# A change to a kernel

A Trainium2 kernel in Tile for eight cores. Each change is traced through the code before it is run; then its result is given, and at the end why.

## The kernel

This version passes the check below. Parts that the changes do not touch are left out, as marked.

~~~python
import concourse.bass as bass
import concourse.tile as tile
from concourse import mybir
from concourse.libnrt import (
    PhysicalAddress,
    get_dma_mask_from_physical,
    logical_to_physical_core_id,
)
from concourse.kernels.custom_comms.operand import DstId, remote_transfer
dt = mybir.dt
AF = mybir.ActivationFunctionType
ALU = mybir.AluOpType
AX = mybir.AxisListType
F32, F32R, BF16, F16, I32 = dt.float32, dt.float32r, dt.bfloat16, dt.float16, dt.int32
NODE = 128
CHIP = [list(range(8))]
SHIFT = 70.0
TWO22 = 1.5 * 4194304.0
def input_shard_spec():
    b = ("core_a", "core_b")
    return {
        "L0_attn_x": (b, "hbm", None),
        "L0_c": (b, None),
        "L1_c": (b, None),
    }
def phys_ids(slot):
    return [logical_to_physical_core_id(lg, slot, trn_type="TRN2") for lg in range(NODE)]
def peer_of(arm, rank_of):
    phys = phys_ids(arm.node_id_4 & 1)
    me_l = phys.index(arm.pa.phys)
    me_r = me_l % 8
    to_r = rank_of(me_r)
    pd = phys[me_l - me_r + to_r]
    mask = get_dma_mask_from_physical(arm.pa.phys, pd)
    pa = PhysicalAddress.from_phys(pd)
    return me_r, DstId(rid=pa.rid, pnc=pa.pnc), mask
def p2p(tc, name, src, dst_of, rank_of, acquire, n_from, nsend=16):
    same = phys_ids(0) == phys_ids(1)
    with tc.collective(replica_groups=CHIP, shared_outs=[acquire], sems=1, stream=name) as cc:
        for arm in tc.SwitchCoreId([mybir.EngineType.Pool], n=NODE if same else 4 * NODE):
            me, to, mask = peer_of(arm, rank_of)
            eng = [e for e in range(16) if mask >> e & 1][:nsend]
            assert len(eng) == nsend, (me, mask)
            cc.remote_dma_fused([
                remote_transfer(
                    dst_ids=[to], dma_engine_mask=sum(1 << e for e in eng),
                    remote_sem=cc.sems[0].sem, src=src, dst=dst_of(me),
                )
            ])
            if n_from(me):
                cc.wait_inc(cc.sems[0], n_from(me) * nsend, acquire=[acquire])
def kernel(tc, ins, outs):
    nc = tc.nc
    V, S, G, T = nc.vector, nc.scalar, nc.gpsimd, nc.tensor
    out = outs[0]
    xin = ins["L0_attn_x"]
    PSUM = bass.MemoryType.PSUM
    NT = 8
    cp_cm = tc.tile_pool(name="const", bufs=1)
    cp = cp_cm.__enter__()
    l0_cm = tc.tile_pool(name="l0", bufs=1)
    l0 = l0_cm.__enter__()
    with tc.high_priority():
        warm = cp.tile([1, 1], F32, name="warm")
        V.memset(warm[:], 0.0)
        S.activation(warm[:], warm[:], AF.Tanh)
        idf = cp.tile([128, 128], F32, name="idf")
        V.memset(idf[:], 1.0)
        G.affine_select(out=idf[:], in_=idf[:], pattern=[[-1, 128]], compare_op=ALU.is_equal, fill=0.0, base=0, channel_multiplier=1)
        idb = cp.tile([128, 128], BF16, name="idb")
        V.tensor_copy(out=idb[:], in_=idf[:])
    xb = l0.tile([128, NT, 256], BF16, name="xb")
    for i in range(4):
        nc.sync.dma_start(out=xb[:, 2 * i:2 * i + 2, :], in_=xin[0, 256 * i:256 * (i + 1), :].rearrange("(t p) c -> p t c", p=128))
    c2 = l0.tile([2, 2, 128], BF16, name="c2")
    nc.scalar.dma_start(out=c2[0:2, 0, :], in_=ins["L0_c"][0, :].rearrange("(k p) -> k p", p=128))
    nc.scalar.dma_start(out=c2[0:2, 1, :], in_=ins["L1_c"][0, :].rearrange("(k p) -> k p", p=128))
    wm = [l0.tile([128, 2, 1536], BF16, name=f"wm{l}", tag="wm") for l in range(1)]
    for j in range(3):
        nc.scalar.dma_start(out=wm[0][:, :, 512 * j:512 * j + 512], in_=ins["L0_wmod"][:, 512 * j:512 * j + 512].rearrange("(k p) c -> p k c", p=128))
    wqk0 = l0.tile([128, 4, 256], BF16, name="wqk0")
    nc.gpsimd.dma_start(out=wqk0[:], in_=ins["L0_attn_W_qk"][:, :].rearrange("(t p) c -> p t c", p=128))
    brow = l0.tile([1, 2, 256], BF16, name="brow")
    nc.gpsimd.dma_start(out=brow[:, 0, :], in_=ins["L0_attn_b_qk"][256:512].unsqueeze(0))
    nc.gpsimd.dma_start(out=brow[:, 1, :], in_=ins["L0_attn_lepe_b"][:].unsqueeze(0))
    win = l0.tile([128, 2, 64], BF16, name="win")
    nc.gpsimd.dma_start(out=win[:], in_=ins["L0_ffn_Win"][:, :].rearrange("(k p) m -> p k m", p=128))
    rows = l0.tile([2, 128], BF16, name="rows")
    nc.gpsimd.dma_start(out=rows[:, :], in_=ins["L0_attn_b_qk"][0:256].rearrange("(k p) -> k p", p=128))
    lw = l0.tile([128, 2, 3], BF16, name="lw")
    nc.sync.dma_start(out=lw[:], in_=ins["L0_attn_lepe_w"][:, 0, :].rearrange("(k p) t -> p k t", p=128))
    r24 = l0.tile([24, 128], BF16, name="r24")
    for i, n in enumerate(("W1", "b1", "W2")):
        nc.sync.dma_start(out=r24[8 * i:8 * i + 8, :], in_=ins[f"L0_ffn_{n}"][:, :].rearrange("(j m) h -> j (m h)", m=8))
    w1d = l0.tile([128, 16], BF16, name="w1d")
    nc.sync.dma_start(out=w1d[0:64, :], in_=ins["L0_ffn_W1"][:, :])
    nc.sync.dma_start(out=w1d[64:128, :], in_=ins["L0_ffn_W1"][:, :])
    bin2 = l0.tile([128, 1], BF16, name="bin2")
    nc.sync.dma_start(out=bin2[0:64, :], in_=ins["L0_ffn_bin_"][:].rearrange("(p o) -> p o", o=1))
    nc.sync.dma_start(out=bin2[64:128, :], in_=ins["L0_ffn_bin_"][:].rearrange("(p o) -> p o", o=1))
    woutp = l0.tile([128, 256], BF16, name="woutp")
    b2p = l0.tile([128, 1], BF16, name="b2p")
# ... lines 103 to 113 left out
    def late_loads():
        w = l0.tile([128, 2, 1536], BF16, name="wm1", tag="wm")
        nc.scalar.dma_start(out=w[:], in_=ins["L1_wmod"][:, :].rearrange("(k p) c -> p k c", p=128))
        wm.append(w)
        for n in ("q", "k", "v", "p"):
            w = l0.tile([128, 2, 256], BF16, name=f"w{n}")
# ... lines 120 to 126 left out
    for n in ("gate", "up"):
        w = cp.tile([128, 6, 256], BF16, name=f"w{n}")
        V.memset(w[:, 5, :], 0.0)
        wgu.append(w)
    wdn = cp.tile([128, 2, 704], BF16, name="wdn")
    mask8 = cp.tile([128, 8], F32, name="mask8")
# ... lines 133 to 135 left out
    ones = cp.tile([128, 128], F32, name="ones")
    V.memset(ones[:], 1.0)
    sel = cp.tile([128, 4, 32], F32, name="sel")
    V.memset(sel[:], 1.0)
    G.affine_select(out=sel[:], in_=sel[:], pattern=[[-32, 4], [0, 32]], compare_op=ALU.is_equal, fill=0.0, base=-16, channel_multiplier=1)
    nlo = cp.tile([128, 1], F32, name="nlo")
    V.memset(nlo[:], -1.0)
    G.affine_select(out=nlo[:], in_=nlo[:], pattern=[[0, 1]], compare_op=ALU.is_ge, fill=0.0, base=-64, channel_multiplier=1)
    nshift = cp.tile([128, 1], F32, name="nshift")
    V.memset(nshift[:], -SHIFT)
    par = cp.tile([128, 8, 2], F32, name="par")
# ... lines 147 to 149 left out
    fl = cp.tile([128, 2], F32, name="fl")
    pid = nc.vector.partition_id()
    V.tensor_copy(out=fl[:], in_=par[:, bass.ds(pid, 1), :].rearrange("p a b -> p (a b)"))
    def rsqrt(out_ap, var_ap, pool, n):
        v = pool.tile([128, n], F32, name="rs_v")
        y = pool.tile([128, n], F32, name="rs_y")
        t = pool.tile([128, n], F32, name="rs_t")
        V.tensor_scalar(out=v[:], in0=var_ap, scalar1=1e-5, scalar2=None, op0=ALU.add)
        V.tensor_scalar(out=y[:].bitcast(I32), in0=v[:].bitcast(I32), scalar1=1, scalar2=None, op0=ALU.logical_shift_right)
        V.tensor_scalar(out=y[:].bitcast(I32), in0=y[:].bitcast(I32), scalar1=-1.0, scalar2=float(0x5F3759DF), op0=ALU.mult, op1=ALU.add)
        V.tensor_scalar(out=v[:], in0=v[:], scalar1=-0.5, scalar2=None, op0=ALU.mult)
        for it in range(3):
            V.tensor_tensor(out=t[:], in0=y[:], in1=y[:], op=ALU.mult)
            V.tensor_tensor(out=t[:], in0=t[:], in1=v[:], op=ALU.mult)
            V.scalar_tensor_tensor(out=out_ap if it == 2 else y[:], in0=t[:], scalar=1.5, in1=y[:], op0=ALU.add, op1=ALU.mult)
    def ln_params(views, pool, P=128):
        n = len(views)
        st = pool.tile([128, n, 6], F32, name="ln_st")
        mv = pool.tile([128, n, 2], F32, name="ln_mv")
        r = pool.tile([128, n], F32, name="ln_r")
        m = pool.tile([128, n], F32, name="ln_m")
        for i, x_ in enumerate(views):
            V.bn_stats(out=st[:, i, :], in_=x_)
            V.bn_aggr(out=mv[:, i, :], in_=st[:, i, :])
        rsqrt(r[:], mv[:, :, 1], pool, n)
        V.scalar_tensor_tensor(out=m[:], in0=mv[:, :, 0], scalar=-1.0, in1=r[:], op0=ALU.mult, op1=ALU.mult)
        return r, m
    def quant(pool, x_, o_, nb, post, aux=V):
        n = nb * 16
        xv = x_.rearrange("p (b k) -> p b k", k=16)
        am = pool.tile([128, nb], F32, name=f"q_am{nb}")
        V.tensor_reduce(out=am[:], in_=xv, axis=AX.X, op=ALU.max, apply_absolute_value=True)
        V.tensor_scalar(out=am[:], in0=am[:], scalar1=1.0 / 6.0, scalar2=1e-12, op0=ALU.mult, op1=ALU.max)
        inv = pool.tile([128, nb], F32, name=f"q_inv{nb}")
        V.reciprocal(out=inv[:], in_=am[:])
        xn = pool.tile([128, n], F32, name=f"q_xn{nb}", tag="q_xn", bufs=2)
        V.tensor_scalar(out=inv[:], in0=inv[:], scalar1=1.0 - 2.0 ** -23, scalar2=None, op0=ALU.mult)
        V.tensor_tensor(out=xn[:].rearrange("p (b k) -> p b k", k=16), in0=xv, in1=inv[:].unsqueeze(2).to_broadcast([128, nb, 16]), op=ALU.mult)
        mg = pool.tile([128, n], F32, name=f"q_mg{nb}", tag="q_mg", bufs=2)
        V.tensor_scalar(out=mg[:].bitcast(I32), in0=xn[:].bitcast(I32), scalar1=0x7F800000, scalar2=None, op0=ALU.bitwise_and)
        V.tensor_scalar(out=mg[:], in0=mg[:], scalar1=1.0, scalar2=TWO22, op0=ALU.max, op1=ALU.mult)
        aux.tensor_tensor(out=xn[:], in0=xn[:], in1=mg[:], op=ALU.add)
        aux.tensor_tensor(out=xn[:], in0=xn[:], in1=mg[:], op=ALU.subtract)
        if post != 1.0:
            V.tensor_scalar(out=am[:], in0=am[:], scalar1=post, scalar2=None, op0=ALU.mult)
        aux.tensor_tensor(out=o_.rearrange("p (b k) -> p b k", k=16), in0=xn[:].rearrange("p (b k) -> p b k", k=16), in1=am[:].unsqueeze(2).to_broadcast([128, nb, 16]), op=ALU.mult)
    def signclamp(pool, ap, n):
        a = pool.tile([128, n], F32, name=f"sc{n}")
        V.tensor_scalar(out=a[:], in0=ap, scalar1=-1.0, scalar2=None, op0=ALU.mult)
        V.tensor_tensor(out=a[:], in0=a[:], in1=ap, op=ALU.max)
        V.tensor_scalar(out=a[:], in0=a[:], scalar1=0.25, scalar2=None, op0=ALU.max)
        s = pool.tile([128, n], F32, name=f"ss{n}")
        V.tensor_scalar(out=s[:], in0=ap, scalar1=0.0, scalar2=2.0, op0=ALU.is_ge, op1=ALU.mult)
        V.scalar_tensor_tensor(out=ap, in0=s[:], scalar=-1.0, in1=a[:], op0=ALU.add, op1=ALU.mult)
    xres = cp.tile([128, NT, 256], F32, name="xres")
    KT = cp.tile([128, 4, 2048], F16, name="KT")
    VT = cp.tile([128, 16, 16, 17], F32, name="VT")
    G.memset(VT[:, :, :, 16:17], 1.0)
    modB = [(l0, cp)[l].tile([128, 6, 256], F32, name=f"modB{l}") for l in range(2)]
    WqP = l0.tile([128, 2, 16, 2, 16], BF16, name="WqP")
    WkP = l0.tile([128, 2, 16, 2, 16], BF16, name="WkP")
    WvT = l0.tile([128, 2, 256], BF16, name="WvT")
    WpT = cp.tile([128, 4, 256], F32, name="WpT")
    QA = cp.tile([128, 4, 1024], F16, name="QA")
    QB = cp.tile([128, 4, 1024], F16, name="QB")
    nlor = cp.tile([128, 1], F32, name="nlor")
    V.tensor_reduce(out=nlor[:], in_=idf[:].rearrange("p (r u d) -> p r u d", u=2, d=16)[:, :, 1, :], axis=AX.XY, op=ALU.add, negate=True)
    w2_cm = tc.tile_pool(name="wk", bufs=2)
    wk = w2_cm.__enter__()
    ps_cm = tc.tile_pool(name="ps", bufs=2, space=PSUM)
    ps = ps_cm.__enter__()
    modC = []
    def modulation(l):
        pc = ps.tile([128, 512], F32, name="pA")
        pcb = pc[:].bitcast(BF16)
        T.transpose(pcb[:, 0:2], c2[0:2, l, :], idb[0:2, 0:2])
        sc = wk.tile([128, 2], F32, name="sc")
        V.tensor_copy(out=sc[:], in_=pcb[:, 0:2])
        th = wk.tile([128, 2], F32, name="th")
        S.activation(th[:], sc[:], AF.Tanh, scale=0.5)
        V.tensor_scalar(out=th[:], in0=th[:], scalar1=1.0, scalar2=0.5, op0=ALU.add, op1=ALU.mult)
        V.tensor_tensor(out=sc[:], in0=sc[:], in1=th[:], op=ALU.mult)
        hl = wk.tile([128, 2, 2], BF16, name="hl")
        V.tensor_copy(out=hl[:, 0, :], in_=sc[:])
        V.tensor_tensor(out=hl[:, 1, :], in0=sc[:], in1=hl[:, 0, :], op=ALU.subtract)
        rep = wk.tile([128, 2, 2, 128], BF16, name="rep")
        V.tensor_copy(out=rep[:], in_=hl[:].unsqueeze(3).to_broadcast([128, 2, 2, 128]))
        for j in range(3):
            pm = ps.tile([128, 512], F32, name="pA")
# ... lines 239 to 248 left out
        mc = cp.tile([128, 6, 2], F32, name=f"modC{l}")
        pm = ps.tile([128, 512], F32, name="pA")
# ... lines 251 to 253 left out
        V.tensor_copy(out=mc[:].rearrange("p a b -> p (a b)"), in_=pm[:, 0:12])
        modC.append(mc)
    SA, CA, GA, SB, CB, GB = range(6)
    with tc.high_priority():
        modulation(0)
    def wtrans(dst_fn, src, nt, eng=None):
        for t in range(nt):
            for k in range(2):
                pw = ps.tile([128, 512], F32, name="pA")
                pwb = pw[:].bitcast(BF16)
                T.transpose(pwb[:, 0:128], src[:, t, 128 * k:128 * k + 128], idb[:])
                dst_fn(k, t, pwb[:, 0:128])
    WqkT = l0.tile([128, 2, 512], F32R, name="WqkT")
    wtrans(lambda k, t, p: V.tensor_copy(out=WqkT[:, k, 128 * t:128 * t + 128], in_=p), wqk0, 4)
    colC = cp.tile([128, 40], F32, name="colC")
    pr = ps.tile([128, 512], F32, name="pA")
    prb = pr[:].bitcast(BF16)
    T.transpose(prb[:, 0:2], rows[:], idb[0:2, 0:2])
    V.tensor_copy(out=colC[:, 0:2], in_=prb[:, 0:2])
    onesb = l0.tile([1, 128], BF16, name="onesb")
    V.memset(onesb[:], 1.0)
    onesr = l0.tile([1, 128], F32R, name="onesr")
    V.tensor_copy(out=onesr[:], in_=ones[0:1, :])
    lrow = l0.tile([1, 256], F32R, name="lrow")
    V.tensor_tensor(out=lrow[:], in0=brow[:, 1, :], in1=modB[0][0:1, GA, :], op=ALU.mult)
    lwf = l0.tile([128, 2, 3], F32, name="lwf")
    V.tensor_tensor(out=lwf[:], in0=lw[:], in1=modC[0][:, GA, :].unsqueeze(2).to_broadcast([128, 2, 3]), op=ALU.mult)
    cdg = l0.tile([128, 2, 3, 256], F32R, name="cdg")
# ... lines 282 to 285 left out
    hT = l0.tile([128, 2, 1026], F32R, name="hT")
    xnr = l0.tile([128, NT, 2, 130], F32, name="xnr")
    V.memset(xnr[:, :, :, 128:130], 1.0)
    r0, m0 = ln_params([xb[:, t, :] for t in range(NT)], wk)
    for t in range(NT):
        V.tensor_scalar(out=xnr[:, t, :, 0:128], in0=xb[:, t, :].rearrange("p (k c) -> p k c", k=2), scalar1=r0[:, t:t + 1], scalar2=m0[:, t:t + 1], op0=ALU.mult, op1=ALU.add)
    def to_chan(dst, src_of, t4, mc, sh, sc_, off):
        for k in range(2):
            pt = ps.tile([128, 512], F32, name="pA")
            for j in range(4):
                T.transpose(pt[:, 128 * j:128 * j + 128], src_of(4 * t4 + j, k), idf[:])
            last = S.activation(dst[:, k, off + 512 * t4:off + 512 * t4 + 512], pt[:], AF.Identity, scale=mc[:, sc_, k:k + 1], bias=mc[:, sh, k:k + 1])
    for t4 in range(2):
        to_chan(hT, lambda t, k: xnr[:, t, k, 0:128], t4, modC[0], SA, CA, 1)
    late_loads()
    kv_ps = [ps.tile([128, 512], F32, name=f"pkv{k}", bufs=1) for k in range(2)]
    for t in range(NT):
        pk = ps.tile([128, 512], F32, name="pA")
# ... lines 304 to 306 left out
        e = wk.tile([128, 256], F32, name="ke", tag="au2")
        em = wk.tile([128, 256], F32, name="kem", tag="au")
        V.tensor_scalar(out=em[:], in0=pk[:, 0:256], scalar1=0.0, scalar2=None, op0=ALU.min)
        S.activation(e[:], em[:], AF.Exp)
        kf = wk.tile([128, 256], F32, name="kf")
        V.scalar_tensor_tensor(out=kf[:], in0=pk[:, 0:256], scalar=0.0, in1=e[:], op0=ALU.max, op1=ALU.add)
        for k in range(2):
            T.matmul(kv_ps[k][:, 0:130], kf[:, 128 * k:128 * k + 128], xnr[:, t, k, :], start=(t == 0), stop=(t == NT - 1))
    snd = l0.tile([128, 2, 132], F32, name="snd")
    for k in range(2):
        V.tensor_copy(out=snd[:, k, 0:130], in_=kv_ps[k][:, 0:130])
        V.tensor_copy(out=snd[:, k, 130:131], in_=hT[:, k, 1024:1025].bitcast(F32))
        V.tensor_copy(out=snd[:, k, 131:132], in_=hT[:, k, 1:2].bitcast(F32))
    rcv = cp.tile([128, 2, 132], F32, name="rcv")
    V.memset(rcv[:], 0.0)
    p2p(tc, "kv", snd[:].rearrange("p a b -> p (a b)"), lambda me: rcv[:].rearrange("p a b -> p (a b)"), lambda r: r ^ 1, rcv[:].rearrange("p a b -> p (a b)"), lambda me: 1)
    qT = l0.tile([128, 2, 1024], F32R, name="qT")
    for t4 in range(2):
        for m in range(2):
            pq = ps.tile([128, 512], F32, name="pA")
            for k in range(2):
                T.matmul(pq[:], WqkT[:, k, 128 * m:128 * m + 128], hT[:, k, 1 + 512 * t4:513 + 512 * t4], start=(k == 0), stop=(k == 1))
            em = wk.tile([128, 512], F32, name="qem", bufs=2)
            V.tensor_scalar(out=em[:], in0=pq[:], scalar1=colC[:, m:m + 1], scalar2=0.0, op0=ALU.add, op1=ALU.min)
            e = wk.tile([128, 512], F32, name="qe", bufs=2)
            S.activation(e[:], em[:], AF.Exp)
            r = wk.tile([128, 512], F32, name="qr", bufs=2)
            V.tensor_scalar(out=r[:], in0=pq[:], scalar1=colC[:, m:m + 1], scalar2=0.0, op0=ALU.add, op1=ALU.max)
            V.tensor_tensor(out=qT[:, m, 512 * t4:512 * t4 + 512], in0=r[:], in1=e[:], op=ALU.add)
    pr = ps.tile([128, 512], F32, name="pA")
    prb = pr[:].bitcast(BF16)
    T.transpose(prb[:, 0:24], r24[:], idb[0:24, 0:24])
    V.tensor_copy(out=colC[:, 16:40], in_=prb[:, 0:24])
    winD = l0.tile([128, 2, 2, 64], F32, name="winD")
    V.tensor_copy(out=winD[:], in_=win[:].unsqueeze(2).to_broadcast([128, 2, 2, 64]))
    m64 = wk.tile([128, 64], F32, name="m64")
    V.tensor_tensor(out=m64[:], in0=idf[:, 0:64], in1=idf[:, 64:128], op=ALU.add)
    Wex = l0.tile([128, 64, 16], F32R, name="Wex")
    V.tensor_tensor(out=Wex[:], in0=m64[:].unsqueeze(2).to_broadcast([128, 64, 16]), in1=w1d[:].unsqueeze(1).to_broadcast([128, 64, 16]), op=ALU.mult)
    Wct = l0.tile([128, 8, 32], F32, name="Wct")
# ... lines 347 to 349 left out
        V.tensor_scalar(out=Wct[:, j, o:o + 8], in0=mask8[:], scalar1=colC[:, 32 + j:33 + j], scalar2=None, op0=ALU.mult)
    binf = l0.tile([128, 1], F32, name="binf")
    V.tensor_copy(out=binf[:], in_=bin2[:])
    b2f = l0.tile([128, 1], F32, name="b2f")
    V.tensor_copy(out=b2f[:], in_=b2p[:])
    WoG = l0.tile([128, 256], F32, name="WoG")
    V.tensor_tensor(out=WoG[:], in0=woutp[:], in1=modB[0][:, GB, :], op=ALU.mult)
    modulation(1)
    def dup(w):
        def f(k, t, p):
            V.tensor_copy(out=w[:, k, 8 * t:8 * t + 8, :, :], in_=p.rearrange("p (r d) -> p r d", d=16).unsqueeze(2).to_broadcast([128, 8, 2, 16]))
        return f
# ... lines 362 to 364 left out
    wpp = l0.tile([128, 2, 16, 32], BF16, name="wpp")
# ... lines 366 to 368 left out
        V.tensor_copy(out=wpp[:, t, :, 0:16], in_=wl1["p"][:, t, :].rearrange("p (r d) -> p r d", d=16))
    for t in range(2):
        for g in range(4):
            pw = ps.tile([128, 512], F32, name="pA")
            pwb = pw[:].bitcast(BF16)
            T.transpose(pwb[:, 0:128], wpp[:, t, 4 * g:4 * g + 4, :].rearrange("p a b -> p (a b)"), idb[:])
            V.tensor_tensor(out=WpT[:, g, 128 * t:128 * t + 128], in0=pwb[:, 0:128], in1=modB[1][:, GA, 128 * t:128 * t + 128], op=ALU.mult)
    kvs = l0.tile([128, 2, 130], F32, name="kvs")
    V.tensor_tensor(out=kvs[:], in0=snd[:, :, 0:130], in1=rcv[:, :, 0:130], op=ALU.add)
    for k in range(2):
        V.tensor_scalar(out=hT[:, k, 0:1], in0=rcv[:, k, 130:131], scalar1=fl[:, 0:1], scalar2=None, op0=ALU.mult)
        V.tensor_scalar(out=hT[:, k, 1025:1026], in0=rcv[:, k, 131:132], scalar1=fl[:, 1:2], scalar2=None, op0=ALU.mult)
    kvb = l0.tile([128, 2, 272], F32R, name="kvb")
    G.memset(kvb[:].bitcast(F32).rearrange("p a b -> p (a b)"), 0.0)
    for k in range(2):
        cs = slice(128 * k, 128 * k + 128)
        u = wk.tile([128, 128], F32, name="kvu")
        V.tensor_tensor(out=u[:], in0=kvs[:, k, 0:128], in1=modB[0][:, CA, cs], op=ALU.mult)
        u2 = wk.tile([128, 128], F32, name="kvu2")
        V.scalar_tensor_tensor(out=u2[:], in0=modB[0][:, SA, cs], scalar=kvs[:, k, 128:129], in1=u[:], op0=ALU.mult, op1=ALU.add)
        V.scalar_tensor_tensor(out=u[:], in0=u2[:], scalar=1.0 / 2048.0, in1=modB[0][:, GA, cs], op0=ALU.mult, op1=ALU.mult)
        V.tensor_tensor(out=kvb[:, k, cs].rearrange("p (a b) -> p a b", b=16), in0=u[:].rearrange("p (a b) -> p a b", b=16), in1=mask8[:].unsqueeze(2).to_broadcast([128, 8, 16]), op=ALU.mult)
        V.tensor_scalar(out=kvb[:, k, 256 + 8 * k:264 + 8 * k], in0=mask8[:], scalar1=kvs[:, k, 128:129], scalar2=1.0 / 2048.0, op0=ALU.mult, op1=ALU.mult)
    def l0_attn(t):
        pn = ps.tile([128, 512], F32, name="pA")
        pe = ps.tile([128, 512], F32, name="pB", bufs=3)
# ... lines 395 to 400 left out
        zr = wk.tile([128, 16], F32, name="zr")
        V.tensor_scalar(out=zr[:], in0=pn[:, 256:272], scalar1=1e-6, scalar2=None, op0=ALU.add)
        V.reciprocal(out=zr[:], in_=zr[:])
        u = wk.tile([128, 256], F32, name="au")
        V.tensor_tensor(out=u[:].rearrange("p (h d) -> p h d", d=16), in0=pn[:, 0:256].rearrange("p (h d) -> p h d", d=16), in1=zr[:].unsqueeze(2).to_broadcast([128, 16, 16]), op=ALU.mult)
        u2 = wk.tile([128, 256], F32, name="au2")
        V.tensor_tensor(out=u2[:], in0=xb[:, t, :], in1=pe[:, 0:256], op=ALU.add)
        (G if t < 4 else V).tensor_tensor(out=xres[:, t, :], in0=u[:], in1=u2[:], op=ALU.add)
    def norm_tiles(dstt, views, pool):
        r, m = ln_params(views, pool)
        for i, x_ in enumerate(views):
            V.tensor_scalar(out=dstt[:, i, 0:256], in0=x_, scalar1=r[:, i:i + 1], scalar2=m[:, i:i + 1], op0=ALU.mult, op1=ALU.add)
    fT = l0.tile([128, 2, 1024], F32, name="fT", tag="xnr")
    def norm4(t4):
        xn = wk.tile([128, 4, 256], F32, name="xn4", bufs=2)
        norm_tiles(xn, [xres[:, 4 * t4 + j, :] for j in range(4)], wk)
        return lambda t, k: xn[:, t % 4, 128 * k:128 * k + 128]
    def l0_ffn(t4):
        p_s = ps.tile([128, 512], F32, name="pA")
        for k in range(2):
            T.matmul(p_s[:], winD[:, k, :, :].rearrange("p a b -> p (a b)"), fT[:, k, 512 * t4:512 * t4 + 512], start=(k == 0), stop=(k == 1))
        s2 = wk.tile([128, 512], F32, name="s2", tag="qem", bufs=2)
        V.tensor_scalar(out=s2[:], in0=p_s[:], scalar1=binf[:, 0:1], scalar2=None, op0=ALU.add)
        shi = wk.tile([128, 512], F32R, name="shi", tag="qe", bufs=2)
        V.tensor_copy(out=shi[:], in_=s2[:])
        shl = wk.tile([128, 512], F32R, name="shl", tag="qr", bufs=2)
        V.scalar_tensor_tensor(out=shl[:], in0=shi[:].bitcast(F32), scalar=nlo[:, 0:1], in1=s2[:], op0=ALU.mult, op1=ALU.add)
        pg = ps.tile([128, 512], F32, name=f"pkv{t4}", bufs=1)
        hid = []
        for ji, j in enumerate((0, 2, 4, 6, 1, 3, 5, 7)):
            px = ps.tile([128, 512], F32, name="pB", bufs=3)
            T.matmul(px[:], Wex[:, 8 * j:8 * j + 8, :].rearrange("p a b -> p (a b)"), shl[:], start=True, stop=True)
            hd = wk.tile([128, 512], F32, name="hid", bufs=4)
            if ji % 2 == 0:
                S.activation(hd[:], px[:], AF.Relu, bias=colC[:, 24 + j:25 + j])
            else:
                V.tensor_scalar(out=hd[:], in0=px[:], scalar1=colC[:, 24 + j:25 + j], scalar2=0.0, op0=ALU.add, op1=ALU.max)
            c = j // 2
            T.matmul(pg[32 * c:32 * c + 32, :], Wct[:, j, :], hd[:], start=(j % 2 == 0), stop=(j % 2 == 1), tile_position=(0, 32 * c), skip_group_check=True)
        gs = wk.tile([128, 512], F32, name="gs", bufs=1)
        V.tensor_scalar(out=gs[:], in0=pg[:], scalar1=b2f[:, 0:1], scalar2=None, op0=ALU.add)
        for j in range(4):
            t = 4 * t4 + j
            po = ps.tile([128, 512], F32, name="pA")
            T.matmul(po[:, 0:256], gs[:, 128 * j:128 * j + 128], WoG[:], start=True, stop=True)
            V.tensor_tensor(out=xres[:, t, :], in0=xres[:, t, :], in1=po[:, 0:256], op=ALU.add)
    h1 = l0.tile([128, 2, 2, 2, 512], F16, name="h1", tag="hT")
    h1o = l0.tile([128, 2, 2, 2, 512], F16, name="h1o", tag="qT")
    G.memset(h1o[:].rearrange("p a b c d -> p (a b c d)"), 0.0)
    def flat(ap):
        return ap.rearrange("p a b c -> p (a b c)")
    def hilo_cols(dst, t4, src_of):
        for k in range(2):
            pt = ps.tile([128, 512], F32, name="pA")
            for j in range(4):
                T.transpose(pt[:, 128 * j:128 * j + 128], src_of(4 * t4 + j, k), idf[:])
            sc_, sh = modC[1][:, CA, k:k + 1], modC[1][:, SA, k:k + 1]
            hf = KT[:, 2 * t4 + k, 1024:2048].bitcast(F32)
            S.activation(hf, pt[:], AF.Identity, scale=sc_, bias=sh)
            S.activation(dst[:, t4, 0, k, :], pt[:], AF.Identity, scale=sc_, bias=sh)
            V.tensor_tensor(out=dst[:, t4, 1, k, :], in0=hf, in1=dst[:, t4, 0, k, :], op=ALU.subtract)
    def mm4(o, lhs_of, rhs_of):
        n = 0
        for e in range(2):
            for k in range(2):
                T.matmul(o, lhs_of(e, k), rhs_of(e, k), start=(n == 0), stop=(n == 3))
                n += 1
    def projq(t4):
        cs = slice(512 * t4, 512 * t4 + 512)
        for g in range(4):
            pq = ps.tile([128, 512], F32, name="pA")
            mm4(pq[:], lambda e, k: WqP[:, k, 4 * g:4 * g + 4, :, :].rearrange("p a b c -> p (a b c)"), lambda e, k: h1[:, t4, e, k, :])
            S.copy(out=QA[:, g, cs], in_=pq[:])
            V.tensor_tensor(out=QB[:, g, cs], in0=pq[:], in1=QA[:, g, cs], op=ALU.subtract)
    def projk(src, t4, off):
        cs = slice(off + 512 * t4, off + 512 * t4 + 512)
        for g in range(4):
            pq = ps.tile([128, 512], F32, name="pA")
            mm4(pq[:], lambda e, k: WkP[:, k, 4 * g:4 * g + 4, :, :].rearrange("p a b c -> p (a b c)"), lambda e, k: src[:, t4, e, k, :])
            khi = wk.tile([128, 512], F16, name="khi", tag="au2")
            (S.copy if g % 2 else V.tensor_copy)(out=khi[:], in_=pq[:])
            V.scalar_tensor_tensor(out=KT[:, g, cs], in0=khi[:], scalar=nlor[:, 0:1], in1=pq[:], op0=ALU.mult, op1=ALU.add)
    def projv(src, t, off):
        pv_ = ps.tile([128, 512], F32, name="pB", bufs=3)
        ts = slice(128 * (t % 4), 128 * (t % 4) + 128)
        mm4(pv_[:, 0:256], lambda e, k: src[:, t // 4, e, k, ts], lambda e, k: WvT[:, k, :])
        V.tensor_copy(out=VT[:, off + t, :, 0:16], in_=pv_[:, 0:256].rearrange("p (h d) -> p h d", d=16))
    for t in range(4):
# ... lines 489 to 515 left out
    CHUNKS = [(256 * i, 256) for i in range(4)]
    NQ = 256
    gp_cm = tc.tile_pool(name="gp", bufs=1)
    gp = gp_cm.__enter__()
    wgT = [gp.tile([128, 2, 704], F32R, name=f"wgT{i}") for i in range(2)]
    wdT = gp.tile([128, 6, 256], BF16, name="wdT")
    gath, oall = [], []
    for c, (q0, nq) in enumerate(CHUNKS):
        gt = gp.tile([128, 8, nq // 128, 256], BF16, name=f"gath{c}")
        gath.append(gt)
        oall.append(gp.tile([128, nq // 128, 256], BF16, name=f"oall{c}"))
    w3_cm = tc.tile_pool(name="w3", bufs=1)
    w3 = w3_cm.__enter__()
    def quant_weights(pM):
        for i in range(2):
            for t in range(0, 6, 2):
                q = w3.tile([128, 704], F32, name="wq")
                xf = w3.tile([128, 704], F32, name="th", bufs=2)
                G.tensor_copy(out=xf[:, 0:512], in_=wgu[i][:, t:t + 2, :].rearrange("p a b -> p (a b)"))
                quant(w3, xf[:, 0:512], q[:, 0:512], 32, 1.0)
                yield 2 if t or i else 5
                pw = pM.tile([128, 512], F32, name="pm")
                n = 256 if t < 4 else 192
                for k in range(2):
                    for u in range(2):
                        m = 128 if t + u < 5 else 64
                        T.transpose(pw[:, 256 * k + 128 * u:256 * k + 128 * u + m], q[0:m, 256 * u + 128 * k:256 * u + 128 * k + 128], idf[0:m, 0:m])
                V.tensor_copy(out=wgT[i][:, :, 128 * t:128 * t + n], in_=pw[:].rearrange("p (k c) -> p k c", k=2)[:, :, 0:n])
                yield 1
        for t in range(2):
            q = w3.tile([128, 704], F32, name="wq")
            xf = w3.tile([128, 704], F32, name="th", bufs=2)
            G.tensor_copy(out=xf[:], in_=wdn[:, t, :])
            quant(w3, xf[:], q[:], 44, 1.0)
            yield 4
            for j0 in range(0, 6, 3):
                pw = pM.tile([128, 512], F32, name="pm")
                for j in range(j0, j0 + 3):
                    n = 128 if j < 5 else 64
                    T.transpose(pw[0:n, 128 * (j - j0):128 * (j - j0) + 128], q[:, 128 * j:128 * j + n], idf[:])
                for j in range(j0, j0 + 3):
                    n = 128 if j < 5 else 64
                    V.tensor_tensor(out=wdT[0:n, j, 128 * t:128 * t + 128], in0=pw[0:n, 128 * (j - j0):128 * (j - j0) + 128], in1=modB[1][0:n, GB, 128 * t:128 * t + 128], op=ALU.mult)
                yield 2
    def outproj(c, j, pM):
        t = CHUNKS[c][0] // 128 + j
        po = pM.tile([128, 512], F32, name="pm")
        for g in range(4):
            T.matmul(po[:, 0:256], oT[c % 2][:, g, 128 * j:128 * j + 128], WpT[:, g, :], start=(g == 0), stop=(g == 3))
        V.tensor_tensor(out=xres[:, t, :], in0=xres[:, t, :], in1=po[:, 0:256], op=ALU.add)
    def ffn_norm(c, aff):
        t0 = CHUNKS[c][0] // 128
        r, m = ln_params([xres[:, t0 + j, :] for j in range(2)], w3)
        xqs = []
        for j in range(2):
            hb = w3.tile([128, 256], F32, name="hb", bufs=2)
            V.tensor_scalar(out=hb[:], in0=xres[:, t0 + j, :], scalar1=r[:, j:j + 1], scalar2=m[:, j:j + 1], op0=ALU.mult, op1=ALU.add)
            aff.tensor_tensor(out=hb[:], in0=hb[:], in1=modB[1][:, CB, :], op=ALU.mult)
            aff.tensor_tensor(out=hb[:], in0=hb[:], in1=modB[1][:, SB, :], op=ALU.add)
            xq = w3.tile([128, 256], F32, name="xq", bufs=2)
            quant(w3, hb[:], xq[:], 16, 1.0)
            xqs.append(xq)
        return xqs
    def ffn_xt(xq, pM, evac):
        xqT = w3.tile([128, 2, 128], F32R, name="xqT", bufs=2)
        pt = pM.tile([128, 512], F32, name="pm")
        for k in range(2):
            T.transpose(pt[:, 128 * k:128 * k + 128], xq[:, 128 * k:128 * k + 128], idf[:])
        evac(out=xqT[:].rearrange("p a b -> p (a b)"), in_=pt[:, 0:256])
        return xqT
    def ffn_gu(xqT, th, cs, pM):
        w = cs.stop - cs.start
        pg = pM.tile([128, 512], F32, name="pm")
        for i in range(2):
            for k in range(2):
                T.matmul(pg[:, 256 * i:256 * i + w], xqT[:, k, :], wgT[i][:, k, cs], start=(k == 0), stop=(k == 1), skip_group_check=True)
        S.activation(th[:, cs], pg[:, 0:w], AF.Tanh, scale=0.5)
        V.scalar_tensor_tensor(out=th[:, cs], in0=th[:, cs], scalar=1.0, in1=pg[:, 0:w], op0=ALU.add, op1=ALU.mult)
        V.scalar_tensor_tensor(out=th[:, cs], in0=th[:, cs], scalar=0.5, in1=pg[:, 256:256 + w], op0=ALU.mult, op1=ALU.mult)
    def ffn_ht(hq, pM, evac):
        pb = pM.tile([128, 512], F32, name="pm")
        pbb = pb[:].bitcast(BF16)
        hqT = w3.tile([128, 6, 128], BF16, name="hqT", bufs=2)
        for k in range(6):
            n = 128 if k < 5 else 64
            T.transpose(pbb[0:n, 128 * k:128 * k + 128], hq[:, 128 * k:128 * k + n], idb[:])
        evac(out=hqT[:, 0:5, :].rearrange("p a b -> p (a b)"), in_=pbb[:, 0:640])
        evac(out=hqT[0:64, 5, :], in_=pbb[0:64, 640:768])
        return hqT
    def ffn_down(c, j, hqT, pM):
        pd = pM.tile([128, 512], F32, name="pm")
        for k in range(6):
            n = 128 if k < 5 else 64
            T.matmul(pd[:, 0:256], hqT[0:n, k, :], wdT[0:n, k, :], start=(k == 0), stop=(k == 5))
        V.tensor_tensor(out=oall[c][:, j, :], in0=xres[:, CHUNKS[c][0] // 128 + j, :], in1=pd[:, 0:256], op=ALU.add)
    GU = [slice(0, 256), slice(256, 512), slice(512, 704)]
    def new_th():
        return w3.tile([128, 704], F32, name="th", bufs=2)
    def quant_h(th, aux=V):
        hq = w3.tile([128, 704], BF16, name="hq", bufs=2)
        quant(w3, th[:], hq[:], 44, 1.0, aux)
        return hq
    def exact_rows(c, pS, pM, eb):
        qlo = CHUNKS[c][0]
        Ss = [pS.tile([128, 1024], F32, name="Sp") for _ in range(2)]
        tp = pS.tile([128, 1024], F32, name="Sp")
        acc = pM.tile([128, 512], F32, name="pm")
        E = eb.tile([128, 1024], F32, name="E")
        ET = eb.tile([128, 1024], F32, name="E")
        kg = w3.tile([128, 1024], F32, name="kg")
        kg16 = kg[:].bitcast(F16)
        qg = w3.tile([128, 2, 128], F16, name="qg")
        for t in range(2):
            ot = w3.tile([128, 4, 4, 32], F32, name="otok")
            V.memset(ot[:].rearrange("p a b c -> p (a b c)"), 0.0)
            V.memset(ot[:, 0, 0, 16:17], 1.0)
            qs = slice(qlo + 128 * t, qlo + 128 * t + 128)
            with tc.For_i(0, 4) as g:
                V.tensor_copy(out=kg16, in_=KT[:, bass.ds(g, 1), :].rearrange("p a b -> p (a b)"))
                for qq in range(2):
                    V.tensor_copy(out=qg[:, qq, :], in_=(QA, QB)[qq][:, bass.ds(g, 1), qs].rearrange("p a b -> p (a b)"))
                for r in range(4):
                    rs = slice(32 * r, 32 * r + 32)
                    for kb in range(4):
                        for qq in range(2):
                            T.matmul(Ss[kb // 2][:, 512 * (kb % 2):512 * (kb % 2) + 512], qg[rs, qq, :], kg16[rs, 512 * kb:512 * kb + 512], start=(qq == 0), stop=(qq == 1), tile_position=(32 * r, 0), skip_group_check=True)
                    mx = w3.tile([128, 4], F32, name="fmx")
                    for f in range(2):
                        V.tensor_reduce(out=mx[:, f:f + 1], in_=Ss[f][:], axis=AX.X, op=ALU.max)
                    V.tensor_tensor(out=mx[:, 2:3], in0=mx[:, 0:1], in1=mx[:, 1:2], op=ALU.max)
                    V.tensor_scalar(out=mx[:, 3:4], in0=mx[:, 2:3], scalar1=-0.25, scalar2=None, op0=ALU.mult)
                    for f in range(2):
                        S.activation(E[:], Ss[f][:], AF.Exp, scale=0.25, bias=mx[:, 3:4])
                        for j in range(8):
                            T.transpose(tp[:, 128 * j:128 * j + 128], E[:, 128 * j:128 * j + 128], idf[:])
                        V.tensor_copy(out=ET[:], in_=tp[:])
                        for j in range(8):
                            kt = 8 * f + j
                            T.matmul(acc[:, 0:17], ET[:, 128 * j:128 * j + 128], VT[:, kt, bass.ds(4 * g + r, 1), :].rearrange("p a b -> p (a b)"), start=(kt == 0), stop=(kt == 15))
                    rr = w3.tile([128, 1], F32, name="frr")
                    V.reciprocal(out=rr[:], in_=acc[:, 16:17])
                    V.tensor_scalar(out=ot[:, bass.ds(g, 1), r, 0:16].rearrange("p a b -> p (a b)"), in0=acc[:, 0:16], scalar1=rr[:, 0:1], scalar2=None, op0=ALU.mult)
            for g in range(4):
                pt = acc
                T.transpose(pt[:, 0:128], ot[:, g, :, :].rearrange("p a b -> p (a b)"), idf[:])
                V.tensor_copy(out=oT[c % 2][:, g, 128 * t:128 * t + 128], in_=pt[:, 0:128])
    def check(c, pM):
        with tc.high_priority():
            k = chk[c % 2]
            bad = w3.tile([128, 3], F32, name="bad")
            V.tensor_reduce(out=bad[:, 0:1], in_=k[:, 0, :], axis=AX.X, op=ALU.max)
            V.tensor_reduce(out=bad[:, 1:2], in_=k[:, 1, :], axis=AX.X, op=ALU.min)
            V.tensor_scalar(out=bad[:, 0:1], in0=bad[:, 0:1], scalar1=1e30, scalar2=None, op0=ALU.is_gt)
            V.tensor_scalar(out=bad[:, 1:2], in0=bad[:, 1:2], scalar1=1e-35, scalar2=None, op0=ALU.is_lt)
            V.tensor_tensor(out=bad[:, 2:3], in0=bad[:, 0:1], in1=bad[:, 1:2], op=ALU.add)
            pf = pM.tile([128, 512], F32, name="pm")
            T.matmul(pf[0:1, 0:1], bad[:, 2:3], ones[:, 0:1], start=True, stop=True)
            flag = w3.tile([1, 1], I32, name="flag", bufs=2)
            V.tensor_copy(out=flag[:], in_=pf[0:1, 0:1])
        return flag
    def guard(c, flag):
        rv = nc.values_load(flag[0:1, 0:1], min_val=0, max_val=256)
        with tc.If(rv > 0):
            exact_rows(c, *pools)
    def ffn(c, pM, evac, aff):
        G.memset(gath[c][:], 0.0)
        if c < 3:
            flag = check(c, pM)
            yield 4
            guard(c, flag)
        for j in range(2):
            outproj(c, j, pM)
            yield 1
        xqs = ffn_norm(c, aff)
        yield 4
        tA = ffn_xt(xqs[0], pM, evac)
        yield 1
        thA = new_th()
        for i in range(2):
            ffn_gu(tA, thA, GU[i], pM)
            yield 2
        tB = ffn_xt(xqs[1], pM, evac)
        yield 1
        ffn_gu(tA, thA, GU[2], pM)
        yield 2
        hA = quant_h(thA)
        thB = new_th()
        for i in range(3):
            ffn_gu(tB, thB, GU[i], pM)
            yield 2
        hB = quant_h(thB)
        hTA = ffn_ht(hA, pM, evac)
        yield 1
        ffn_down(c, 0, hTA, pM)
        yield 3
        hTB = ffn_ht(hB, pM, evac)
        yield 1
        ffn_down(c, 1, hTB, pM)
        yield 1
        gather(c)
    def gather(c):
        q0, nq = CHUNKS[c]
        gt = gath[c]
        p2p(tc, f"out{c}", oall[c][:].rearrange("p a b -> p (a b)"), lambda me: gt[:, me, :, :].rearrange("p a b -> p (a b)"), lambda r: 0,
            gt[:].rearrange("p r a b -> p (r a b)"), lambda me: 8 if me == 0 else 0, nsend=8)
        ov = out[:, :, :].rearrange("b (h t p) c -> p b h t c", h=2, p=128)
        t0, nt = q0 // 128, nq // 128
        for r in range(8):
            nc.sync.dma_start(out=ov[:, r // 2, r % 2, t0:t0 + nt, :], in_=gt[:, r, :, :])
    oT = [w3.tile([128, 4, NQ], F32, name=f"oT{i}") for i in range(2)]
    chk = [w3.tile([128, 2, 4], F32, name=f"chk{i}") for i in range(2)]
    pools = []
    EPE, EACT = mybir.EngineType.PE, mybir.EngineType.Activation
    with tc.tile_pool(name="pS", bufs=3, space=PSUM) as pS, tc.tile_pool(name="pV", bufs=1, space=PSUM) as pV, \
            tc.tile_pool(name="pM", bufs=1, space=PSUM) as pM, tc.tile_pool(name="eb", bufs=6) as eb, \
            tc.manual_schedule(engines={EPE, EACT}):
        pools.extend([pS, pM, eb])
        PVt = pV.tile([128, 512], F32, name="PVt")
        V.memset(PVt[:], 0.0)
        def scores(c, g, kp):
            qs = slice(CHUNKS[c][0], CHUNKS[c][0] + NQ)
            Ss = [pS.tile([128, 1024], F32, name="Sp") for _ in range(2)]
            for i in range(2):
                kt = 2 * kp + i
                for qq in range(2):
                    for h in range(4):
                        o = 512 * (h % 2) + NQ * i
                        T.matmul(Ss[h // 2][:, o:o + NQ], KT[32 * h:32 * h + 32, g, 128 * kt:128 * kt + 128], (QA, QB)[qq][32 * h:32 * h + 32, g, qs], start=(qq == 0), stop=(qq == 1), tile_position=(32 * h, 0), skip_group_check=True)
            Es = []
            for f in range(2):
                E = eb.tile([128, 1024], F32, name="E")
                S.activation(E[:], Ss[f][:], AF.Exp, scale=0.25, bias=nshift[:, 0:1])
                Es.append(E)
            return Es
        def pv(c, g, kp, Es):
            for i in range(2):
                kt = 2 * kp + i
                for h in range(4):
                    o = 512 * (h % 2) + NQ * i
                    T.matmul(PVt[32 * h:32 * h + 17, 0:NQ], VT[:, kt, 4 * g + h, :], Es[h // 2][:, o:o + NQ], start=(kt == 0), stop=(kt == 15), tile_position=(0, 32 * h), skip_group_check=True)
        def fin(c, g):
            osb = w3.tile([128, NQ], F32, name="osb", bufs=2)
            S.copy(out=osb[:], in_=PVt[:, 0:NQ])
            rc = w3.tile([128, NQ], F32, name="rc", bufs=2)
            with tc.high_priority():
                V.tensor_scalar(out=rc[:], in0=osb[:], scalar1=1e-36, scalar2=None, op0=ALU.max)
                V.reciprocal(out=rc[:], in_=rc[:])
            yield 3
            Db = pM.tile([128, 512], F32, name="pm")
            T.matmul(Db[:, 0:NQ], sel[:].rearrange("p a b -> p (a b)"), rc[:], start=True, stop=True)
            with tc.high_priority():
                V.tensor_tensor(out=oT[c % 2][:, g, :], in0=osb[:], in1=Db[:, 0:NQ], op=ALU.mult)
                V.tensor_reduce(out=chk[c % 2][:, 0, g:g + 1], in_=Db[:, 0:NQ], axis=AX.X, op=ALU.max)
                V.tensor_reduce(out=chk[c % 2][:, 1, g:g + 1], in_=Db[:, 0:NQ], axis=AX.X, op=ALU.min)
        jobs = []
        def step():
            for job in list(jobs):
                job[1] -= 1
                if job[1] <= 0:
                    nxt = next(job[0], None)
                    if nxt is None:
                        jobs.remove(job)
                    else:
                        job[1] = nxt
        prev = None
        jobs.append([quant_weights(pM), 0])
        for c in range(4):
            for g in range(4):
                for kp in range(8):
                    step()
                    Es = scores(c, g, kp)
                    if prev is not None:
                        pv(*prev)
                        if prev[2] == 7:
                            jobs.append([fin(prev[0], prev[1]), 0])
                            if prev[1] == 3:
                                jobs.append([ffn(prev[0], pM, V.tensor_copy, G), 5])
                    prev = (c, g, kp, Es)
        while len(jobs) > 0:
            step()
        pv(*prev)
        for _ in fin(3, 3):
            pass
        guard(3, check(3, pM))
    with tc.tile_pool(name="pT", bufs=6, space=PSUM) as pT:
        G.memset(gath[3][:], 0.0)
        for j in range(2):
            outproj(3, j, pT)
        xqs = ffn_norm(3, V)
        xqT = [ffn_xt(xqs[j], pT, S.copy) for j in range(2)]
        th = [new_th() for j in range(2)]
        hq = [w3.tile([128, 704], BF16, name="hq", bufs=2) for j in range(2)]
        for cs in GU:
            for j in range(2):
                ffn_gu(xqT[j], th[j], cs, pT)
            for j in range(2):
                quant(w3, th[j][:, cs], hq[j][:, cs], (cs.stop - cs.start) // 16, 1.0)
        for j in range(2):
            ffn_down(3, j, ffn_ht(hq[j], pT, S.copy), pT)
    gather(3)
    w3_cm.__exit__(None, None, None)
    gp_cm.__exit__(None, None, None)
    cp_cm.__exit__(None, None, None)
~~~

## The check

Each version is built for the chip and then run in the instruction-level simulator with its race detector on. The run must end, and the outputs must be finite and agree with the reference within bounds. A version can fail by a data race, a semaphore race, a deadlock, NaN or inf, wrong values, a read of memory that it has not written, or a refusal by the build. The simulator fills memory that was never written with NaN and refuses most reads of bytes that still belong to an earlier tile. Tile gives a tile its slot at its first write; tiles of one tag take their slots in the order in which the code first writes them, while other ready work may be reordered; a deadlock over slots is found when the kernel is built.

## Change 1, to the kernel above

~~~diff
--- before.py
+++ after.py
@@ -420,9 +420,9 @@
         for k in range(2):
             T.matmul(p_s[:], winD[:, k, :, :].rearrange("p a b -> p (a b)"), fT[:, k, 512 * t4:512 * t4 + 512], start=(k == 0), stop=(k == 1))
         s2 = wk.tile([128, 512], F32, name="s2", tag="qem", bufs=2)
-        V.tensor_scalar(out=s2[:], in0=p_s[:], scalar1=binf[:, 0:1], scalar2=None, op0=ALU.add)
+        S.activation(s2[:], p_s[:], AF.Identity, bias=binf[:, 0:1])
         shi = wk.tile([128, 512], F32R, name="shi", tag="qe", bufs=2)
-        V.tensor_copy(out=shi[:], in_=s2[:])
+        S.activation(shi[:], p_s[:], AF.Identity, bias=binf[:, 0:1])
         shl = wk.tile([128, 512], F32R, name="shl", tag="qr", bufs=2)
         V.scalar_tensor_tensor(out=shl[:], in0=shi[:].bitcast(F32), scalar=nlo[:, 0:1], in1=s2[:], op0=ALU.mult, op1=ALU.add)
         pg = ps.tile([128, 512], F32, name=f"pkv{t4}", bufs=1)
@@ -438,7 +438,7 @@
             c = j // 2
             T.matmul(pg[32 * c:32 * c + 32, :], Wct[:, j, :], hd[:], start=(j % 2 == 0), stop=(j % 2 == 1), tile_position=(0, 32 * c), skip_group_check=True)
         gs = wk.tile([128, 512], F32, name="gs", bufs=1)
-        V.tensor_scalar(out=gs[:], in0=pg[:], scalar1=b2f[:, 0:1], scalar2=None, op0=ALU.add)
+        S.activation(gs[:], pg[:], AF.Identity, bias=b2f[:, 0:1])
         for j in range(4):
             t = 4 * t4 + j
             po = ps.tile([128, 512], F32, name="pA")
@@ -557,19 +557,19 @@
                     n = 128 if j < 5 else 64
                     V.tensor_tensor(out=wdT[0:n, j, 128 * t:128 * t + 128], in0=pw[0:n, 128 * (j - j0):128 * (j - j0) + 128], in1=modB[1][0:n, GB, 128 * t:128 * t + 128], op=ALU.mult)
                 yield 2
-    def outproj(c, j, pM):
+    x3 = w3.tile([128, 2, 256], F32, name="x3")
+    def outproj(c, j, pM, src=None):
         t = CHUNKS[c][0] // 128 + j
         po = pM.tile([128, 512], F32, name="pm")
         for g in range(4):
-            T.matmul(po[:, 0:256], oT[c % 2][:, g, 128 * j:128 * j + 128], WpT[:, g, :], start=(g == 0), stop=(g == 3))
-        V.tensor_tensor(out=xres[:, t, :], in0=xres[:, t, :], in1=po[:, 0:256], op=ALU.add)
+            T.matmul(po[:, 0:256], (oT[c % 2] if src is None else src)[:, g, 128 * j:128 * j + 128], WpT[:, g, :], start=(g == 0), stop=(g == 3))
+        V.tensor_tensor(out=x3[:, j, :], in0=xres[:, t, :], in1=po[:, 0:256], op=ALU.add)
     def ffn_norm(c, aff):
-        t0 = CHUNKS[c][0] // 128
-        r, m = ln_params([xres[:, t0 + j, :] for j in range(2)], w3)
+        r, m = ln_params([x3[:, j, :] for j in range(2)], w3)
         xqs = []
         for j in range(2):
             hb = w3.tile([128, 256], F32, name="hb", bufs=2)
-            V.tensor_scalar(out=hb[:], in0=xres[:, t0 + j, :], scalar1=r[:, j:j + 1], scalar2=m[:, j:j + 1], op0=ALU.mult, op1=ALU.add)
+            V.tensor_scalar(out=hb[:], in0=x3[:, j, :], scalar1=r[:, j:j + 1], scalar2=m[:, j:j + 1], op0=ALU.mult, op1=ALU.add)
             aff.tensor_tensor(out=hb[:], in0=hb[:], in1=modB[1][:, CB, :], op=ALU.mult)
             aff.tensor_tensor(out=hb[:], in0=hb[:], in1=modB[1][:, SB, :], op=ALU.add)
             xq = w3.tile([128, 256], F32, name="xq", bufs=2)
@@ -607,7 +607,7 @@
         for k in range(6):
             n = 128 if k < 5 else 64
             T.matmul(pd[:, 0:256], hqT[0:n, k, :], wdT[0:n, k, :], start=(k == 0), stop=(k == 5))
-        V.tensor_tensor(out=oall[c][:, j, :], in0=xres[:, CHUNKS[c][0] // 128 + j, :], in1=pd[:, 0:256], op=ALU.add)
+        V.tensor_tensor(out=oall[c][:, j, :], in0=x3[:, j, :], in1=pd[:, 0:256], op=ALU.add)
     GU = [slice(0, 256), slice(256, 512), slice(512, 704)]
     def new_th():
         return w3.tile([128, 704], F32, name="th", bufs=2)
@@ -615,7 +615,7 @@
         hq = w3.tile([128, 704], BF16, name="hq", bufs=2)
         quant(w3, th[:], hq[:], 44, 1.0, aux)
         return hq
-    def exact_rows(c, pS, pM, eb):
+    def exact_rows(c, dst, pS, pM, eb):
         qlo = CHUNKS[c][0]
         Ss = [pS.tile([128, 1024], F32, name="Sp") for _ in range(2)]
         tp = pS.tile([128, 1024], F32, name="Sp")
@@ -658,13 +658,12 @@
             for g in range(4):
                 pt = acc
                 T.transpose(pt[:, 0:128], ot[:, g, :, :].rearrange("p a b -> p (a b)"), idf[:])
-                V.tensor_copy(out=oT[c % 2][:, g, 128 * t:128 * t + 128], in_=pt[:, 0:128])
-    def check(c, pM):
+                V.tensor_copy(out=dst[:, g, 128 * t:128 * t + 128], in_=pt[:, 0:128])
+    def check(c0, c1, pM):
         with tc.high_priority():
-            k = chk[c % 2]
             bad = w3.tile([128, 3], F32, name="bad")
-            V.tensor_reduce(out=bad[:, 0:1], in_=k[:, 0, :], axis=AX.X, op=ALU.max)
-            V.tensor_reduce(out=bad[:, 1:2], in_=k[:, 1, :], axis=AX.X, op=ALU.min)
+            V.tensor_reduce(out=bad[:, 0:1], in_=chk[:, 0, 4 * c0:4 * c1], axis=AX.X, op=ALU.max)
+            V.tensor_reduce(out=bad[:, 1:2], in_=chk[:, 1, 4 * c0:4 * c1], axis=AX.X, op=ALU.min)
             V.tensor_scalar(out=bad[:, 0:1], in0=bad[:, 0:1], scalar1=1e30, scalar2=None, op0=ALU.is_gt)
             V.tensor_scalar(out=bad[:, 1:2], in0=bad[:, 1:2], scalar1=1e-35, scalar2=None, op0=ALU.is_lt)
             V.tensor_tensor(out=bad[:, 2:3], in0=bad[:, 0:1], in1=bad[:, 1:2], op=ALU.add)
@@ -673,18 +672,28 @@
             flag = w3.tile([1, 1], I32, name="flag", bufs=2)
             V.tensor_copy(out=flag[:], in_=pf[0:1, 0:1])
         return flag
-    def guard(c, flag):
+    def guard(chunks, flag):
         rv = nc.values_load(flag[0:1, 0:1], min_val=0, max_val=256)
         with tc.If(rv > 0):
-            exact_rows(c, *pools)
+            for c in chunks[:-1]:
+                exact_rows(c, oT[1], *pools)
+                for _ in ffn_body(c, pools[1], V.tensor_copy, V, oT[1]):
+                    pass
+            exact_rows(chunks[-1], oT[chunks[-1] % 2], *pools)
     def ffn(c, pM, evac, aff):
         G.memset(gath[c][:], 0.0)
-        if c < 3:
-            flag = check(c, pM)
+        if c == 2:
+            flag = check(0, 3, pM)
             yield 4
-            guard(c, flag)
+            guard([0, 1, 2], flag)
+            gather(0)
+        yield from ffn_body(c, pM, evac, aff)
+        if c == 2:
+            gather(1)
+            gather(2)
+    def ffn_body(c, pM, evac, aff, src=None):
         for j in range(2):
-            outproj(c, j, pM)
+            outproj(c, j, pM, src)
             yield 1
         xqs = ffn_norm(c, aff)
         yield 4
@@ -712,7 +721,6 @@
         yield 1
         ffn_down(c, 1, hTB, pM)
         yield 1
-        gather(c)
     def gather(c):
         q0, nq = CHUNKS[c]
         gt = gath[c]
@@ -723,7 +731,7 @@
         for r in range(8):
             nc.sync.dma_start(out=ov[:, r // 2, r % 2, t0:t0 + nt, :], in_=gt[:, r, :, :])
     oT = [w3.tile([128, 4, NQ], F32, name=f"oT{i}") for i in range(2)]
-    chk = [w3.tile([128, 2, 4], F32, name=f"chk{i}") for i in range(2)]
+    chk = w3.tile([128, 2, 16], F32, name="chk")
     pools = []
     EPE, EACT = mybir.EngineType.PE, mybir.EngineType.Activation
     with tc.tile_pool(name="pS", bufs=3, space=PSUM) as pS, tc.tile_pool(name="pV", bufs=1, space=PSUM) as pV, \
@@ -765,8 +773,8 @@
             T.matmul(Db[:, 0:NQ], sel[:].rearrange("p a b -> p (a b)"), rc[:], start=True, stop=True)
             with tc.high_priority():
                 V.tensor_tensor(out=oT[c % 2][:, g, :], in0=osb[:], in1=Db[:, 0:NQ], op=ALU.mult)
-                V.tensor_reduce(out=chk[c % 2][:, 0, g:g + 1], in_=Db[:, 0:NQ], axis=AX.X, op=ALU.max)
-                V.tensor_reduce(out=chk[c % 2][:, 1, g:g + 1], in_=Db[:, 0:NQ], axis=AX.X, op=ALU.min)
+                V.tensor_reduce(out=chk[:, 0, 4 * c + g:4 * c + g + 1], in_=Db[:, 0:NQ], axis=AX.X, op=ALU.max)
+                V.tensor_reduce(out=chk[:, 1, 4 * c + g:4 * c + g + 1], in_=Db[:, 0:NQ], axis=AX.X, op=ALU.min)
         jobs = []
         def step():
             for job in list(jobs):
@@ -796,7 +804,7 @@
         pv(*prev)
         for _ in fin(3, 3):
             pass
-        guard(3, check(3, pM))
+        guard([3], check(3, 4, pM))
     with tc.tile_pool(name="pT", bufs=6, space=PSUM) as pT:
         G.memset(gath[3][:], 0.0)
         for j in range(2):
~~~

### Trace

**Step 1. The diff, hunk by hunk.**
- `l0_ffn`: `s2`, `shi` and `gs` move from `V` to `S.activation(..., AF.Identity, bias=...)`. The tags `qem`, `qe`, `gs` and the PSUM tiles `p_s`, `pg` stay.
- `x3`, [128, 2, 256] F32, is a new `w3` tile. `outproj` writes it and no longer updates `xres`. `ffn_norm` and `ffn_down` read it.
- `exact_rows` takes `dst`. `check` takes a range of chunks. `chk` becomes one [128, 2, 16] tile.
- `guard` takes a list and may run `exact_rows` and `ffn_body` for chunks 0 and 1 inside the `If`, with `oT[1]` as scratch.
- `ffn` checks only at `c == 2`, and the gathers of chunks 0, 1 and 2 all fall in that job.
- `fin` writes column `4 * c + g` of `chk`. The tail calls `guard([3], check(3, 4, pM))`.

**Step 2. Are the new ScalarE forms legal and equal in value?**
`S.activation(s2[:], p_s[:], AF.Identity, bias=binf[:, 0:1])` reads fp32 PSUM and writes SBUF. The bias is a [128, 1] fp32 tile written by `V.tensor_copy(out=binf[:], in_=bin2[:])`. ScalarE may read PSUM, and the Trainium skill gives the instruction as func(scale * in + bias), so the value is p_s + bias.
`shi` is F32R, an output type that `to_chan` also gives an Identity activation into `hT`. The residual `shl` is still `shi * nlo + s2`, with both taken from the same sum.
`pg` has all 128 rows written: c = 0..3 covers 32c..32c+31, each with a start and a stop matmul. First writes still go s2, shi, shl.

**Step 3. Does the space still fit?**
Bytes per partition, with small tiles rounded to 32:
- `cp`: wgu 6144, wdn 2816, xres 8192, KT 16384, VT 17408, modB1 6144, WpT 4096, QA and QB 16384, rcv 1056, idf/idb/ones/sel 1792, the rest about 544. Sum 80960.
- `gp`: wgT 11264, wdT 3072, gath 32768, oall 4096. Sum 51200.
- `w3` before: wq 2816, th 5632, q_xn and q_mg 11264, am/inv 896, hb/xq/xqT 6144, hqT 3072, hq 2816, statistics 256, bad and flag 96, kg 4096, qg 512, otok 2048, fmx and frr 64, osb and rc 4096, oT 8192, chk 64. Sum 52064.
- `eb`: 24576.

Before: 208800. The change adds 2048 for `x3` and 64 for `chk`, giving 210912. The limit of about 208 KiB is about 212,800, so about 1,900 bytes remain. The left-out lines could add `cp` tiles; nothing printed names any. This counts `l0` and `wk` as closed in the left-out part. On printed lines it fits.

**Step 4. When is `oT[1]` free for scratch?**
The `ffn(2)` job is appended at (c=3, g=0, kp=0), after `step()`, with count 5. It counts down at kp=1..4 and runs at kp=5: memset, `check(0, 3, pM)`, `yield 4`. It resumes at (3,1,1) and emits `guard([0, 1, 2], flag)`.
`fin(3, 0)` is appended at (3,1,0) after `step()`, so its first part also runs at (3,1,1). It stands later in `jobs`, and that part writes only `osb` and `rc`. Its write to `oT[1][:, 0, :]` comes at (3,1,4), after the guard in program order.
The other side is chunk 1's data in `oT[1]`: `ffn(1)` runs `outproj` at steps 5 and 6 of chunk 2 and does not come back to it. The scratch use falls in the gap.

**Step 5. Does the correction path recompute from intact inputs?**
For c=0: `exact_rows(0, oT[1])` uses qlo=0 in QA/QB, and KT and VT are not rewritten. `outproj(0, j, pM, oT[1])` computes `x3 = xres + po`. Since `xres` is no longer updated by `outproj`, a second projection does not add twice. `ffn_down` then overwrites `oall[0]`.
c=1 repeats this. Last comes `exact_rows(2, oT[2 % 2])`, that is `oT[0]`, which chunk 2's later `outproj` reads with `src=None`.
For [3], `chunks[:-1]` is empty and the destination is `oT[1]`, which the tail reads.

**Step 6. Could a tag deadlock inside the `If`?**
`exact_rows` takes all three `Sp` slots. Earlier scores tiles have been consumed by their Exp, which stands before the guard in PE/ACT order. `eb` has 6 slots: the pending `prev` holds 2, and a call holds 2.
`acc` takes the single `pm` slot. Its last read is the copy into `dst`, before `ffn_body`'s first `po`. Inside `ffn_body` each `pm` is evacuated before the next is written.
`xq`, `xqT`, `th`, `hq` and `hqT` each have two slots and two tiles live at most. Does anything outside hold `th`? `quant_weights` yields 5+1, five pairs of 2+1, and twice 4+2+2, so it ends at step 37. `ffn(0)` first needs `th` at about step 44. `ffn(1)` ends at step 31 of its chunk, before the guard. No slot is held across the block by a later reader.

**Step 7. Is `x3` reused too early?**
In `ffn(0)` the offsets run: outproj at 5 and 6, norm at 7, last `ffn_down` at 30. `ffn(1)` writes `x3` at 32+5=37. `ffn(2)` starts its body at offset 9 and ends `ffn_down` at 34, drained by `while len(jobs) > 0`, before the tail's `outproj(3, j, pT)`. Each rewrite follows the last read in program order, and Tile orders those accesses.

**Step 8. Are all read `chk` columns written?**
`check(0, 3)` reads columns 0:12. Column 11 is written by the second part of `fin(2, 3)`, run at (3,0,4), and the check is at (3,0,5). `check(3, 4)` reads 12:16 after `fin(3, 3)`. The tile is never reused per chunk, so high priority cannot mix two chunks. All 128 rows of `Db` are written, because `sel` has 128 columns.

**Step 9. The delayed gathers.**
`gather(0)` is emitted after the `If`, so it reads the final `oall[0]`. Gathers 1 and 2 follow `ffn_body(2)`. No collective lies inside the `If`, so a flag that differs between cores changes no send count. Core 0 expects 8 senders × 8, and every core issues out0, out1, out2, out3 in that order.
Each `gath[c]` memset precedes its own collective. The Pool wait in `gather(0)` delays the `G` work of `ffn_norm(2)`, but every peer sends before it would wait. The p2p handshake sits inside the builder's collective and is not judged here. In the `If`, `aff=V` and `aux=V` keep GpSimd off that path, and no PSUM operand reaches it.

**Step 10. Weighing.**
No fault was found. The riskiest new access is the use of `oT[1]` in the `If` while chunk 3 is under way. It is closed by the `jobs` order and by `yield 3` in `fin`, which puts the first chunk-3 write at (3,1,4), after the guard at (3,1,1). The residual risks are the about 1,900 bytes of space and the larger `If` body. The forecast is a pass.

Verdict before the run: it passes the check (chance of passing: 78 in 100).

### Result

The version deadlocked.

~~~text
concourse.bass_interp.DeadlockException: Deadlock detected!
Tile E_7473 (needed by I-7468, BassTileConditionalBlock from kernel.py::677) is waiting for a slot of tag 'E' (without tag= or offset=, a tile's tag is its name) of pool 'eb' (bufs=6); only 2 of that tag's slots are held (by E_7442, E_7444), but this control-flow block can't start until as many are free as its body uses.
If the tiles on a line above must be live at the same time, raise bufs= for their tag or give some of them another tag.
Core 0, ins I-9302, BassTileSwitchBlock from kernel.py::40 deadlocked waiting for instruction I-8145, InstTensorTensor from kernel.py::610 to complete in instruction I-9302
Core 0, ins I-9302, BassTileSwitchBlock from kernel.py::40 deadlocked waiting for instruction I-8127, InstTensorTensor from kernel.py::610 to complete in instruction I-9302
Core 0, ins I-9879, InstDMACopy from kernel.py::732 deadlocked waiting for instruction I-9776, InstRemoteWaitInc from kernel.py::51 to complete in instruction I-9879
Core 0, ins I-9879, InstDMACopy from kernel.py::732 deadlocked waiting for instruction I-9430, InstRemoteWaitInc from kernel.py::51 to complete in instruction I-9879
Core 0, ins I-9879, InstDMACopy from kernels/tile_own_5c419c1dce7
~~~

## Trying a fix

The conditional block I-7468 (line 677, the `tc.If` in `guard`) lacks free slots for `E_7473`. Tag `E` has six; `E_7442` and `E_7444` hold two, evidently the pair in `prev`, whose `pv` follows `step()` and thus the block. Four are free. The change made `guard([0, 1, 2], flag)` call `exact_rows` three times, each drawing `E` and `ET`: six tiles in one body, where the old guard drew two. The lines for I-9302 and I-9879 are waits on work held up behind it; the last line is cut. The block must use at most four slots. One pair drawn in `guard` and shared by the sequential calls suffices; two more bufs would need 8192 bytes. `Sp` and `pm` have no such later reader outside; nor do the two-slot `w3` tags.

~~~diff
--- before.py
+++ after.py
@@ -616,11 +616,9 @@
         quant(w3, th[:], hq[:], 44, 1.0, aux)
         return hq
-    def exact_rows(c, dst, pS, pM, eb):
+    def exact_rows(c, dst, E, ET, pS, pM):
         qlo = CHUNKS[c][0]
         Ss = [pS.tile([128, 1024], F32, name="Sp") for _ in range(2)]
         tp = pS.tile([128, 1024], F32, name="Sp")
         acc = pM.tile([128, 512], F32, name="pm")
-        E = eb.tile([128, 1024], F32, name="E")
-        ET = eb.tile([128, 1024], F32, name="E")
         kg = w3.tile([128, 1024], F32, name="kg")
         kg16 = kg[:].bitcast(F16)
@@ -676,9 +674,12 @@
         rv = nc.values_load(flag[0:1, 0:1], min_val=0, max_val=256)
         with tc.If(rv > 0):
+            pS, pM, eb = pools
+            E = eb.tile([128, 1024], F32, name="E")
+            ET = eb.tile([128, 1024], F32, name="E")
             for c in chunks[:-1]:
-                exact_rows(c, oT[1], *pools)
+                exact_rows(c, oT[1], E, ET, pS, pM)
                 for _ in ffn_body(c, pools[1], V.tensor_copy, V, oT[1]):
                     pass
-            exact_rows(chunks[-1], oT[chunks[-1] % 2], *pools)
+            exact_rows(chunks[-1], oT[chunks[-1] % 2], E, ET, pS, pM)
     def ffn(c, pM, evac, aff):
         G.memset(gath[c][:], 0.0)
~~~

The guarded body now draws two `E` slots, as the passing version did, so two held by `prev` still leave four free. Sharing the pair adds no bytes, and Tile orders each rewrite after the previous reads, as it already did across both values of `t`. The remaining risk is a fault hidden by the deadlock, in the larger block or in the delayed gathers; the other tags appear free at the guard. A pass is likely. Chance of passing: 82 in 100.

The patched version passed the check.

The run confirms that drawing one pair of `E` tiles for the whole `If` removes the deadlock, with the gathers as the change places them; the patched version was not run on a chip. For the check the patch cures the fault: the body's need falls to two slots. It gives up only a possible overlap between successive `exact_rows` calls, which already share `kg`, `qg` and `pm`, and keeps every part of the change.

## Why change 1 failed

The rule comes from the message: a control-flow block "can't start until as many are free as its body uses". The free slots are counted for the whole `If`, before it starts. In the first kernel each `guard` held one `exact_rows`, so two `E` tiles stood against at least four free slots, and the `pv` of `prev` could safely come after the block.

On a chip. The build stops while the instructions are being ordered, so no program exists and nothing reaches a chip.

The trace in hindsight. Step 6 failed. It noted "`eb` has 6 slots: the pending `prev` holds 2, and a call holds 2", which makes 2 + 2 the peak. That counts one call, while the unit that must be counted is the whole `If`. The step's closing words, that no slot is held across the block by a later reader, are false as well: the two `E` tiles of `prev` are read by the `pv` emitted after the block. Step 4's placing of the guard at (3,1,1) held, and the order `step()`, `scores`, `pv(*prev)`, which `manual_schedule` keeps on PE, shows that `prev` could not be released first.

The exact counting rule is printed only in the message. In the patched version the two `ffn_body` calls still create four `th` tiles against `bufs=2`, and the three `exact_rows` calls nine `Sp` tiles against `bufs=3`, so the requirement is likely capped at `bufs`.

Step 9 also erred, without bearing on this failure, if by the Pool wait in `gather(0)` that delays the `G` work of `ffn_norm(2)` it meant `cc.wait_inc`: as called here that only declares the count and itself holds no engine, and this core's later accesses to the acquired `gath[0]` wait for it.

To carry over. When a change puts more calls inside one Tile `If`, count each tag's tiles over the whole body (likely up to its `bufs`), not per call, and compare with the slots left by tiles outside the body whose last reader must come after the block, as `manual_schedule` makes it here.
